# A change to a kernel

A Trainium2 kernel in raw Bass. Each change is traced through the code before it is run; then its result is given, and at the end why.

## The kernel

This version passes the check below. Parts that the changes do not touch are left out, as marked.

~~~python
from contextlib import ExitStack
import numpy as np
import concourse.bass as bass
from concourse import mybir
ALU = mybir.AluOpType
ACT = mybir.ActivationFunctionType
AX = mybir.AxisListType.X
F32 = mybir.dt.float32
BF16 = mybir.dt.bfloat16
I32 = mybir.dt.int32
P = 128
NEG = -1.0e30
RING = 16
INNER = 8
COPIES = 16
ROWS = 72
UNITS = 5
GROUPS = 4
NU = UNITS * GROUPS
# ... lines 20 to 26 stand in the diff
ACT_AT = (dict(val=2, seed=1, xt=-6, qk0=-5, qk1=-2, out0=12, out1=1, rx=2, rexp=6, yt=4, ysq=12, zt=7, h0=8, h1=9, h2=10, h3=10, xb2=3, part0=4, half0=4, last0=6, part1=8, half1=9, last1=10, xar=-7, xa=1),
    dict(out1=0, rx=0, xb2=2, rexp=3, yt=4, zt=6, ysq=6, h0=6, h1=6, h2=7, h3=7, xa=3))
DVE_AT = (dict(norm0=-3, norm1=1, norm2=1, lg=2, top2=3, top2b=3, vsum=0, o0=1, o1=1, wo=4, ffn=13, astat=13, place=5, place2=6, tab0=6, tab1=6, tab2=9, ln=16, xstat=16, xb=19),
    dict(lg=1, top2=1, top2b=2, vsum=0, place=3, place2=3, tab0=4, tab1=17, tab2=21, o0=1, o1=2, wo=5, ffn=8, astat=9, ln=12, xstat=13, xb=15))
POOL_AT = (dict(far=9, yroot=11, aroot=14, xroot=19, sc0=5, sc1=10, sc2=13, sc3=17, sc4=22, sc5=22, sc6=23, sc7=23),
    dict(yroot=6, aroot=9, xroot=9, sc0=0, sc1=5, sc2=8, sc3=10, sc4=11, sc5=11, sc6=11, sc7=11))
WEIGHTS_AT = (14, 3)
FIRST = 24
EARLY = 40
TABLE_AT = 5
PADS_AT = 32
STEPS = 16
M1_USES = ("rx", "logits", "vsum", "o0", "o1", "yt", "wo", "zt", "h0", "h1", "h2", "h3", "ffn", "count")
ROUTE_USES = ("rx", "logits", "count")
def bucket_starts(buckets, max_distance):
    exact = buckets // 2
    d = np.arange(1, 4 * max_distance)
    big = exact + (np.log((d / exact).astype(np.float32)) / np.float32(np.log(max_distance / exact))
                   * (buckets - exact)).astype(np.int32)
    of = np.where(d < exact, d, np.minimum(big, buckets - 1))
    return [int(d[np.argmax(of >= r)]) for r in range(exact, buckets)]
def block_kernel(nc, x_d, ln1_d, wq_d, wk_d, wv_d, rel_d, scale_d, wo_d, ln2_d, w1_d, w2_d,
                 router_d, gate_d, up_d, down_d, out_d):
    NB, S, D = x_d.shape
    BUCKETS, H = rel_d.shape
    DH = D // H
    HID = w1_d.shape[1]
    E, I, _ = gate_d.shape
    T = S // P
    NT = NB * T
    NTOK = NB * S
    HC = HID // P
    IC = [(c * P, min(P, I - c * P)) for c in range((I + P - 1) // P)]
    REGION = NTOK + P
    DUMMY = E * REGION
    STILES = (2 * NTOK + E * (P - 1)) // P
    ROW = D + 2
# ... lines 64 to 71 stand in the diff
    cfar_d = nc.dram_tensor("cfar", [H, 1], F32)
    with ExitStack() as ctx:
        def sb(name, shape, dt=F32):
            return ctx.enter_context(nc.sbuf_tensor(name, shape, dt))
        def sem(name):
            return ctx.enter_context(nc.semaphore(name))
        X = sb("X", [P, NT, D])
        XA = sb("XA", [P, T, D])
        WALL0 = 22528
        arena = sb("arena", [P, WALL0 + E * WEXP])
        KS = arena[:, 0:4096].bitcast(BF16).rearrange("p (h t) -> p h t", h=H)
        QS = arena[:, 4096:8192].bitcast(BF16).rearrange("p (h t) -> p h t", h=H)
        TAB = arena[:, 8192:14336].rearrange("p (h c) -> p h c", h=H)
        V2 = [arena[:, at:at + 2048].rearrange("p (t c) -> p t c", t=T) for at in (WALL0, 14336)]
        V2F = [arena[:, at:at + 1024].rearrange("p (t c) -> p t c", t=2) for at in (WALL0 + 2048, 16384)]
        EB = [arena[:, 17408 + 1024 * u:17408 + 1024 * (u + 1)] for u in range(UNITS)]
        PP = arena[:, WALL0 + 3072:WALL0 + 4608].bitcast(BF16).rearrange("p (m c s) -> p m c s", m=2, c=3)
        QK = arena[:, WALL0 + 4608:WALL0 + 5632].rearrange("p (t c) -> p t c", t=T)
        SQ = arena[:, WALL0 + 5632:WALL0 + 6656].rearrange("p (t c) -> p t c", t=T)
        XAR = arena[:, WALL0 + 6656:WALL0 + 7168].rearrange("p (t c) -> p t c", t=T)
        XART = arena[:, WALL0 + 7168:WALL0 + 7680]
        WALL = arena[:, WALL0:WALL0 + E * WEXP]
        assert E * WEXP >= 7680
        WQKV = sb("WQKV", [P, 3 * D])
        WO = sb("WO", [P, D])
        W1 = sb("W1", [P, HID])
        W2 = sb("W2", [P, HC, D])
        RT = sb("RT", [P, E])
        LNW = sb("LNW", [P, 2])
        SCB = sb("SCB", [P, H])
        IDN = sb("IDN", [P, P])
# ... lines 103 to 116 left out
        RD = sb("RD", [P, T, H])
        YN = sb("YN", [P, T, D])
        YT = sb("YT", [P, S])
        Y = sb("Y", [P, T, D])
        VROW = sb("VROW", [1, D])
        ZT = sb("ZT", [P, S])
        H1T = sb("H1T", [P, HC, S])
        A = sb("A", [P, T, D])
        STP = sb("STP", [P, 2, T, 6])
        MVP = sb("MVP", [P, 2, T, 2])
        SSY = sb("SSY", [P, T])
        RZ = sb("RZ", [P, 4, T])
        NM = sb("NM", [P, 2, T])
        MH = sb("MH", [P, 2 * T])
        IDLE = sb("IDLE", [P, P])
        FEPS = sb("FEPS", [P, 1])
        FNW = sb("FNW", [P, 2, 2 * T])
        XBA = sb("XBA", [P, 2, T, 2, ROW])
        XB = [XBA[:, r] for r in range(2)]
        XBT = sb("XBT", [P, S])
        R = 2 * T
        LG = sb("LG", [P, R, E])
        LG2 = sb("LG2", [P, R, E])
        OH = sb("OH", [P, 2, R, E])
        EQ = sb("EQ", [P, R, E])
        REV = sb("REV", [P, R, E])
        MX = sb("MX", [P, 4, R])
        EX = sb("EX", [P, R, E + 1])
        MM = sb("MM", [P, R, E])
        TB = sb("TB", [P, E])
        POS = sb("POS", [P, R, E])
# ... lines 148 to 154 stand in the diff
        NTE = sb("NTE", [P, E], I32)
        NTF = sb("NTF", [P, 4, E])
        SIO = sb("SIO", [P, STILES])
        SRF = sb("SRF", [P, 2, STILES])
        SRI = sb("SRI", [P, 2, STILES], I32)
        rows = EB[UNITS - 1][0:H, :]
        BR, CMR, RB = rows[:, 0:3 * P], rows[:, 3 * P:4 * P], rows[:, 4 * P:4 * P + BUCKETS]
        CMW = EB[UNITS - 1][:, 3 * P:4 * P]
        GM, SCP = rows[:, 5 * P:5 * P + 1], rows[:, 5 * P + 1:5 * P + 2]
        CF = sb("CF", [P, H])
        WRAW = OS[:, :, :].rearrange("p a b -> p (a b)")[:, 0:3 * D]
        W1R = OS[:, :, :].rearrange("p a b -> p (a b)")[:, 3 * D:3 * D + HID]
        SCM = sb("SCM", [P, 2, max(FIRST, EARLY - FIRST, STILES - EARLY), E])
        XGA = sb("XGA", [P, INNER * ROW])
        YSA = sb("YSA", [P, INNER * D])
        XGB = arena[:, 8192:8192 + (RING - INNER) * ROW]
        YSB = arena[:, 8192 + (RING - INNER) * ROW:8192 + (RING - INNER) * (ROW + D)]
        XG = [a[:, ROW * r:ROW * (r + 1)] for a, n in ((XGA, INNER), (XGB, RING - INNER)) for r in range(n)]
        YS = [a[:, D * r:D * (r + 1)] for a, n in ((YSA, INNER), (YSB, RING - INNER)) for r in range(n)]
# ... lines 174 to 179 stand in the diff
        MOE0 = 4 * 2 * I
        XGT = [arena[:, MOE0 + P * r:MOE0 + P * (r + 1)] for r in range(2)]
        SGB = [arena[:, MOE0 + 2 * P + NIC * P * r:MOE0 + 2 * P + NIC * P * (r + 1)] for r in range(2)]
        HTB = [arena[:, MOE0 + 2 * P + NIC * P * (2 + r):MOE0 + 2 * P + NIC * P * (3 + r)] for r in range(2)]
        assert MOE0 + 2 * P + 4 * NIC * P <= 8192
        SC = ctx.enter_context(nc.psum_tensor("SC", [P, 2, 1024], F32))
        CMB = SC[:, :, :].rearrange("p a b -> p (a b)").rearrange("p (h c) -> p h c", h=H)
        OA = ctx.enter_context(nc.psum_tensor("OA", [P, 512], F32))
        M0 = ctx.enter_context(nc.psum_tensor("M0", [P, 512], F32))
        M1S = [ctx.enter_context(nc.psum_tensor(f"M1{r}", [P, 512], F32)) for r in range(2)]
        x_in = [sem(f"x_in{i}") for i in range(4)]
        w_in = sem("w_in")
        rel_in = sem("rel_in")
        w2_in = sem("w2_in")
        const_rdy = sem("const_rdy")
        wq_rdy = sem("wq_rdy")
        bias_rows = sem("bias_rows")
        bias_dram = sem("bias_dram")
        bias_in = [sem("bias_in0"), sem("bias_in1")]
        cm_full = sem("cm_full")
        tab_raw = sem("tab_raw")
        tab_exp = sem("tab_exp")
        tab_rdy = sem("tab_rdy")
        v2_const = sem("v2_const")
        var_rdy = sem("var_rdy")
        rseed_rdy = sem("rseed_rdy")
        st_rdy = sem("st_rdy")
        xa_rdy = sem("xa_rdy")
        dve_step = sem("dve_step")
        pool_step = sem("pool_step")
        xar_rdy = sem("xar_rdy")
        m0_full, m0_free = sem("m0_full"), sem("m0_free")
        rest_full = sem("rest_full")
        nib_rdy = sem("nib_rdy")
        m1_full, m1_free = [sem("m1_full0"), sem("m1_full1")], [sem("m1_free0"), sem("m1_free1")]
        v2f_rdy = sem("v2f_rdy")
        ss_rdy = sem("ss_rdy")
        rs_rdy = sem("rs_rdy")
        seed_rdy = sem("seed_rdy")
        qk_norm = sem("qk_norm")
        part1_rdy = sem("part1_rdy")
        part2_rdy = sem("part2_rdy")
        parts_out = [sem("parts_out0"), sem("parts_out1")]
        kq_in = [sem("kq_in0"), sem("kq_in1")]
        kq_first = sem("kq_first")
        qk_done = sem("qk_done")
        exp_done = sem("exp_done")
        mul_dve, mul_pool = sem("mul_dve"), sem("mul_pool")
        pv_done = sem("pv_done")
        o_out = sem("o_out")
        yn_rdy = sem("yn_rdy")
        ssy_rdy = sem("ssy_rdy")
        yroot_rdy = sem("yroot_rdy")
        a_stat = sem("a_stat")
        a_rstd = sem("a_rstd")
        x1_stat = sem("x1_stat")
        x1_rstd = sem("x1_rstd")
        xb_rdy = sem("xb_rdy")
        xb2_rdy = sem("xb2_rdy")
        route_d = sem("route_d")
        route_e = sem("route_e")
        route_m = sem("route_m")
        route_w = sem("route_w")
# ... lines 243 to 249 stand in the diff
        stg_in = [sem(f"stg_in{i}") for i in range(NST)]
        wt_full, wt_free = sem("wt_full"), sem("wt_free")
        xg_in = [sem(f"xg_in{i}") for i in range(RING)]
        xt_full, xt_rdy = sem("xt_full"), sem("xt_rdy")
        wsel_rdy = sem("wsel_rdy")
        gate_full, up_full, sg_rdy, h_rdy = sem("gate_full"), sem("up_full"), sem("sg_rdy"), sem("h_rdy")
        y_full, ys_rdy = sem("y_full"), sem("ys_rdy")
        ys_out = [sem(f"ys_out{i}") for i in range(RING)]
        yt_in = [sem(f"yt_in{b}") for b in range(NB)]
        sum_full = sem("sum_full")
        f_stat, f_rstd, f_ln = sem("f_stat"), sem("f_rstd"), sem("f_ln")
        f_out = [sem("f_out0"), sem("f_out1")]
        f_seed, f_sum = sem("f_seed"), sem("f_sum")
        out_done = [sem("out_done0"), sem("out_done1")]
        assert EARLY * P <= 2 * (NTOK - 2 * S) - E * (P - 1)
        assert FIRST * P <= 2 * (NTOK - 4 * S) - E * (P - 1)
        block = ctx.enter_context(nc.Block())
        x_v = x_d.rearrange("b (i p) d -> p (b i) d", p=P)
        out_v = out_d.rearrange("b (i p) d -> p (b i) d", p=P)
        N_W, N_REL, N_W2 = 5, 3, 4
        HX = NT // 4
        HG = H // GROUPS
        USES0 = 6
        def uses(body):
            return sorted((k for k in M1_USES if (body % 2 and 3 <= body <= NB + 1 if k == "count" else
                                                  2 <= body <= NB + 1 if k in ROUTE_USES else 1 <= body <= NB)),
                          key=PE_AT[body >= NB].get)
        def use1(body, k):
            return sum(len(uses(c)) for c in range(body)) + uses(body).index(k)
        def bank1(body, k):
# ... lines 280 to 296 left out
        assert len(SUMS) == NB
# ... lines 298 to 310 left out
        assert HIGH * P // I * WEXP >= 4608
# ... lines 312 to 321 left out
        def copy_lot(copy, i):
            todo = []
            for j, blk in enumerate(lots[i]):
# ... lines 325 to 364 left out
        def weights_offset(eng, s):
            return eng.value_load(SRI[0:1, 1, s:s + 1], min_val=0, max_val=(E - 1) * WEXP)
        @block.sync
        def _(sp):
# ... lines 369 to 371 left out
            with nc.allow_non_contiguous_dma(reason="small vectors"):
                sp.dma_start(LNW[:, 0:1], ln1_d.rearrange("(h a) -> h a", a=1)).then_inc(w_in, 16)
                sp.dma_start(LNW[:, 1:2], ln2_d.rearrange("(h a) -> h a", a=1)).then_inc(w_in, 16)
                for n, w in enumerate((wq_d, wk_d, wv_d)):
                    sp.dma_start(WRAW[:, n * D:(n + 1) * D], w).then_inc(w_in, 16)
                sp.dma_start(RB[:, :], rel_d.rearrange("r h -> h r")).then_inc(rel_in, 16)
                sp.dma_start(SCP[:, :], scale_d.rearrange("(h a) -> h a", a=1)).then_inc(rel_in, 16)
                sp.dma_start(NWB[:, 0:H], bass.AP(scale_d.tensor, scale_d.offset, [[0, P], [1, H]])).then_inc(rel_in, 16)
                for i in range(1, 4):
                    load_x(i)
                sp.dma_start(W1R, w1_d).then_inc(w2_in, 16)
                sp.dma_start(W2[:, :, :], w2_d.rearrange("(c p) n -> p c n", p=P)).then_inc(w2_in, 16)
                sp.dma_start(RT[:, :], router_d.rearrange("e h -> h e")).then_inc(w2_in, 16)
                sp.dma_start(WO[:, :], wo_d).then_inc(w2_in, 16)
            sp.wait_ge(bias_rows, 1)
            with nc.allow_non_contiguous_dma(reason="broadcasts"):
                sp.dma_start(toe_d.ap()[:, :, 0:3 * P], BR.unsqueeze(1).broadcast_to([H, COPIES, 3 * P])).then_inc(bias_dram, 16)
                sp.dma_start(cfar_d.ap(), BR[:, 3 * P - 1:3 * P]).then_inc(bias_dram, 16)
                sp.wait_ge(bias_dram, 32)
                sp.dma_start(CF[:, :], bass.AP(cfar_d, 0, [[0, P], [1, H]])).then_inc(bias_in[0], 16)
            def load_bias(half):
                h0 = H // 2 * half
                for k in range(0, P, COPIES):
                    sp.dma_start(TAB[k:k + COPIES, h0:h0 + H // 2, P:3 * P],
                                 bass.AP(toe_d, P - k + h0 * PITCH * COPIES, [[PITCH - 1, COPIES], [PITCH * COPIES, H // 2], [1, 2 * P]])
                                 ).then_inc(bias_in[half], 16)
            load_bias(0)
            wrows = [w.rearrange("e i h -> (e i) h").rearrange("(n p) h -> p n h", p=P) for w in (gate_d, up_d)]
            def stage(i):
                if i >= NST:
                    sp.wait_ge(wt_full, i - NST + 1)
                kind, a, c = lots[i][0]
                k = len(lots[i])
                if kind == "gu":
                    dst = WST[i % NST][:, 0:P * k].rearrange("p (n h) -> p n h", h=P)
                    sp.dma_start(dst, wrows[a][:, c:c + k, :]).then_inc(stg_in[i % NST], 16)
                else:
                    sp.dma_start(WST[i % NST][:, 0:I], down_d[a]).then_inc(stg_in[i % NST], 16)
# ... lines 410 to 415 stand in the diff
                    sp.wait_ge(m0_free, USES0 * b + 5 + m)
                    sp.dma_start(parts_d.ap()[r, m].rearrange("c p t -> p c t"), PP[:, m, :, :]).then_inc(parts_out[m], 16)
                def rows(h0, n, done):
                    at = 2 * r * 3 * P * S + h0 * S
                    sp.wait_ge(parts_out[0], 16 * (b + 1))
                    for c in range(3):
                        sp.dma_start(QS[24 * c:24 * c + 24, h0:h0 + n, :],
                                     bass.AP(parts_d, at + c * P * S, [[H * S, DH], [0, 3], [1, n * S]])
                                     ).then_inc(done, 16)
                    sp.wait_ge(parts_out[1], 16 * (b + 1))
                    for c in range(3):
                        sp.dma_start(KS[24 * c:24 * c + 24, h0:h0 + n, :],
                                     bass.AP(parts_d, at + 3 * P * S, [[H * S, DH], [P * S, 3], [1, n * S]])
                                     ).then_inc(done, 16)
                for half in range(2):
                    if b == NB - 1 and half:
                        for i in range(NHI, NHI + 4):
                            stage(i)
                    if b > 0:
                        sp.wait_ge(qk_done, NU * (b - 1) + NU // 2 * (half + 1))
                    if b == 0 and half == 0:
                        rows(0, HG, kq_first)
                        rows(HG, HG, kq_in[0])
                        load_bias(1)
# ... lines 440 to 453 stand in the diff
                    sp.wait_ge(mul_pool, by_pool)
                if s >= RING:
                    sp.wait_ge(ys_out[r], 16 * it)
                sp.dma_start(XG[r][:, :], slots_d.ap()[bass.ds(row, P), :]).then_inc(xg_in[r], 16)
            sp.wait_ge(table_rdy, 1)
            sp.wait_ge(wt_full, NWT)
            for r in range(2):
                sp.wait_ge(scattered[r], 16 * (NT - 4 * T))
            for s in range(EARLY):
                if s == FIRST:
                    sp.wait_ge(table_rdy, 2)
                    for r in range(2):
                        sp.wait_ge(scattered[r], 16 * (NT - 2 * T))
                load(s, s % RING, s // RING)
                if s == PADS_AT:
# ... lines 469 to 485 stand in the diff
                store(sp, b)
            for r in range(2):
                sp.wait_ge(out_done[r], 16 * NB // 2)
        @block.tensor
        def _(pe):
            def take0(b, k):
                if USES0 * b + k > 0:
                    pe.wait_ge(m0_free, USES0 * b + k)
            def take1(body, k):
                if use1(body, k) > 1:
                    pe.wait_ge(free1(body, k), use1(body, k) // 2)
            def turn4(bank, src):
                for t in range(T):
                    mm = pe.transpose(bank[:, P * t:P * (t + 1)], src[:, t, :], IDN[:, :])
                return mm
            def keep_busy(n, bank=M1S[1]):
                for _ in range(n):
                    pe.matmul(bank[:, 0:2 * P], IDN[:, :], IDN[:, :].unsqueeze(1).broadcast_to([P, 2, P]), start=True, stop=True)
            def pre_xt(b):
                take0(b, 0)
                pe.wait_ge(xar_rdy, b + 1)
                turn4(M0, XAR).then_inc(m0_full, 1)
            def pre_qk(b, i):
                take0(b, 1 + i)
                if b == 0 and i == 0:
                    pe.wait_ge(wq_rdy, 1)
                for k in range(2):
                    t = 2 * i + k
                    mm = pe.matmul(M0[:, 2 * D * k:2 * D * (k + 1)], XART[:, P * t:P * (t + 1)], WQKV[:, 0:2 * D], start=True, stop=True)
                mm.then_inc(m0_full, 1)
            def pre_val(b):
                take0(b, 3)
                for t in range(T):
                    mm = pe.matmul(M0[:, D * t:D * (t + 1)], XART[:, P * t:P * (t + 1)], WQKV[:, 2 * D:3 * D], start=True, stop=True)
                mm.then_inc(m0_full, 1)
            def pre_turn(b, m):
                take0(b, 4 + m)
                pe.wait_ge(qk_norm, b + 1)
                for t in range(T):
                    mm = pe.matmul(M0[:, P * t:P * (t + 1)], QK[:, t, D * m:D * (m + 1)], IDN[:, :], is_transpose=True,
# ... lines 526 to 534 left out
            def peel(b, m, k):
                pe.wait_ge((part1_rdy, part2_rdy)[k], 2 * b + m + 1)
                if b == 0 and m == 0 and k == 0:
                    pe.wait_ge(nib_rdy, 1)
# ... lines 539 to 608 left out
            def on_m1(body, k):
# ... lines 610 to 619 left out
                elif k == "vsum":
                    mm = pe.matmul(M1[0:1, 0:P], XSUM[:, b:b + 1], WQKV[:, 2 * D:3 * D], start=True, stop=True)
# ... lines 622 to 641 left out
                elif k == "rx":
                    pe.wait_ge(xb_rdy, b + 1)
                    for t in range(T):
                        mm = pe.transpose(M1[:, P * t:P * (t + 1)], XB[b % 2][:, t, 0, 0:D], IDN[:, :])
# ... lines 646 to 658 left out
            def weights(i):
# ... lines 660 to 664 left out
                for j, (kind, a, c) in enumerate(lots[i]):
# ... lines 666 to 668 left out
            def xt(s, r, nload):
                pe.wait_ge(xg_in[r % RING], nload)
                pe.wait_ge(xt_rdy, s)
                pe.transpose(M0[:, 0:P], XG[r % RING][:, 0:D], IDN[:, :]).then_inc(xt_full, 1)
            def gu(s, r):
                pe.wait_ge(wsel_rdy, s + 1)
                if s + 1 == STILES:
                    pe.wait_ge(xt_rdy, s + 1)
                for m in range(2):
                    for c, (i0, n) in enumerate(IC):
# ... lines 679 to 681 left out
            def down(s, r, off):
# ... lines 683 to 685 left out
                for c, (i0, n) in enumerate(IC):
                    mm = pe.matmul(OA[:, 0:P], HTB[r % 2][0:n, P * c:P * (c + 1)],
                                   WALL[0:n, bass.ds(off + 2 * I + P * c, P)], start=c == 0, stop=c == NIC - 1)
# ... lines 689 to 691 left out
            def step(s, r, it):
                if s + 1 < STILES:
                    xt(s + 1, r + 1, 16 * (it + 1 + (r + 1) // RING))
                if s < STILES:
# ... lines 696 to 698 left out
            def early(s):
                if s == 0:
# ... lines 701 to 704 left out
                    pe.transpose(M0[:, 0:P], XG[0][:, 0:D], IDN[:, :]).then_inc(xt_full, 1)
# ... lines 706 to 710 left out
            pe.wait_ge(const_rdy, 1)
# ... lines 712 to 769 left out
            for s in range(EARLY, STILES + 1):
# ... lines 771 to 778 left out
        def _(act):
# ... lines 780 to 863 left out
            def evac_y(s, r):
                act.wait_ge(y_full, s + 1)
                act.activation(YS[r % RING], OA[:, 0:P], ACT.Copy, scale=XG[r % RING][:, D:D + 1]).then_inc(ys_rdy, 1)
            def step(s, r):
                if s + 1 < STILES:
                    evac_x(s + 1, r + 1)
                if s < STILES:
# ... lines 871 to 897 left out
            for b in range(NB + 2):
                at = ACT_AT[b >= NB]
                for n in positions(b):
# ... lines 901 to 924 left out
                    for k, name in enumerate(("xt", "qk0", "qk1")):
# ... lines 926 to 945 left out
                    if b >= 2 and n == at["xb2"]:
                        act.wait_ge(xb_rdy, b - 1)
                        x2 = XB[b % 2]
                        act.activation(x2[:, :, 1, 0:D], x2[:, :, 0, 0:D], ACT.Copy).then_inc(xb2_rdy, 1)
# ... lines 950 to 956 left out
            for s in range(EARLY, STILES + 1):
# ... lines 958 to 984 left out
        def _(dve):
            steps = [0]
            def link(ins):
                steps[0] += 1
                ins.then_inc(dve_step, 1)
                dve.wait_ge(dve_step, steps[0])
# ... lines 991 to 1016 left out
            for m in range(2):
                new = WQKV[:, D * m:D * (m + 1)].rearrange("p (d a b j) -> p a b j d", a=2, b=2, j=4)
                old = WRAW[:, D * m:D * (m + 1)].rearrange("p (a j b d) -> p a b j d", a=2, b=2, j=4)
                for a in range(2):
                    dve.tensor_scalar(new[:, a], old[:, a], LNW[:, 0:1], None, ALU.mult)
            dve.tensor_scalar(WQKV[:, 2 * D:3 * D], WRAW[:, 2 * D:3 * D], LNW[:, 0:1], None, ALU.mult).then_inc(wq_rdy, 1)
# ... lines 1023 to 1128 left out
            def shares(b):
# ... lines 1130 to 1134 left out
                dve.tensor_copy(XBA[:, :, :, 0, D], w)
                dve.tensor_tensor(XBA[:, :, :, 1, D], w, EX[:, :, E].rearrange("p (r t) -> p r t", r=2), ALU.mult).then_inc(route_w, 1)
# ... lines 1137 to 1141 left out
                                       TB[:, :].unsqueeze(1).broadcast_to([P, R, E]), ALU.add))
                dve.tensor_tensor(TB[:, :], TB[:, :], M1[:, R * E:(R + 1) * E], ALU.add).then_inc(free1(b + 2, "count"), 1)
                link(dve.tensor_tensor(PSEL[:, :, :, :], OH[:, :, :, :], POS[:, :, :].unsqueeze(1).broadcast_to([P, 2, R, E]), ALU.mult))
                dve.wait_ge(*drained(b + 2, "count"))
                link(dve.tensor_reduce(POSF[:, :, :], PSEL[:, :, :, :], AX, ALU.add))
                if q >= 2:
                    for r in range(2):
                        dve.wait_ge(scattered[r], 16 * 2 * T * (q - 1))
                dve.tensor_copy(IDX[q % 2][:, :, :], POSF[:, :, :]).then_inc(idx_rdy, 1)
                dve.wait_ge(idx_rdy, q + 1)
            def expert_tiles(last):
                link(dve.tensor_tensor(NTF[:, 0, :], TB[:, :], EROW[:, :], ALU.subtract))
                link(dve.tensor_scalar(NTE[:, :], NTF[:, 0, :], float(P - 1) if last else 0.0, None, ALU.add))
                link(dve.tensor_scalar(NTE[:, :], NTE[:, :], 7, None, ALU.logical_shift_right))
                link(dve.tensor_copy(NTF[:, 0, :], NTE[:, :]))
                link(dve.tensor_tensor(NTF[:, 0, :], NTF[:, 0, :], AE[:, 0:E], ALU.subtract))
                dve.tensor_tensor_scan(NTF[:, 1, :], ONES[:, 0:E], NTF[:, 0, :], 0.0, ALU.mult, ALU.add)
                link(dve.tensor_tensor(NTF[:, 2, :], AE[:, 1:E + 1], AE[:, 0:E], ALU.subtract))
                link(dve.tensor_tensor(NTF[:, 2, :], NTF[:, 2, :], NTF[:, 0, :], ALU.subtract))
                dve.tensor_scalar(NTF[:, 3, 0:1], AE[:, 0:1], float(P), None, ALU.mult)
                link(dve.tensor_scalar(NTF[:, 2, :], NTF[:, 2, :], float(P), float(REGION), ALU.mult, ALU.add))
            def past_starts(n):
                sh = [P, n, E]
                past, up = SCM[:, 0, 0:n], SCM[:, 1, 0:n]
                link(dve.tensor_tensor(past, SIO[:, 0:n].unsqueeze(2).broadcast_to(sh),
                                       NTF[:, 1, :].unsqueeze(1).broadcast_to(sh), ALU.is_ge))
                link(dve.tensor_tensor(up, past, NTF[:, 2, :].unsqueeze(1).broadcast_to(sh), ALU.mult))
            def slot_table(s0, n):
                past, up = SCM[:, 0, 0:n], SCM[:, 1, 0:n]
                row, exp = SRF[:, 0, s0:s0 + n], SRF[:, 1, s0:s0 + n]
                dve.tensor_reduce(row, up, AX, ALU.add)
# ... lines 1173 to 1179 stand in the diff
                dve.tensor_tensor(AE[:, 0:1], AE[:, 0:1], NTF[:, 1, 0:1], ALU.add)
                link(dve.tensor_tensor(NTF[:, 0, 1:E], NTF[:, 1, 1:E], NTF[:, 1, 0:E - 1], ALU.subtract))
                link(dve.tensor_tensor(AE[:, 1:E], AE[:, 1:E], NTF[:, 0, 1:E], ALU.add))
            def hidden(s, r):
                dve.wait_ge(sg_rdy, s + 1)
                dve.wait_ge(up_full, s + 1)
                for k, c0, c1 in CHUNKS:
                    ins = dve.tensor_tensor(HTB[r % 2][0:k, c0:c1], SGB[r % 2][0:k, c0:c1], SC[0:k, r % 2, 512 + c0:512 + c1],
                                            ALU.mult)
                ins.then_inc(h_rdy, 1)
            def select(s):
                if s in (FIRST, EARLY):
                    dve.wait_ge(table_rdy, 2 if s == FIRST else 3)
                dve.tensor_copy(WSEL[s % 4], WALL[:, bass.ds(weights_offset(dve, s), 2 * I)]).then_inc(wsel_rdy, 1)
            def step(s, r):
                if s + 2 < STILES:
                    select(s + 2)
                hidden(s, r)
            dve.memset(AE[:, :], 0.0)
            x_moments(T, HX)
            dve.wait_ge(x_in[1], 16)
            x_moments(HX, 2 * HX)
            norm_sums(0)
            norm_roots(0)
            norm_apply(0)
            for i in range(2, 4):
                dve.wait_ge(x_in[i], 16)
                x_moments(HX * i, HX * (i + 1))
            x_variances(T, NT)
            x_roots(1, T, NT)
            def raw_table(half, cm):
# ... lines 1211 to 1222 left out
            dve.wait_ge(const_rdy, 1)
# ... lines 1224 to 1228 left out
            for b in range(NB + 2):
                at = DVE_AT[b >= NB]
                for n in positions(b):
# ... lines 1232 to 1269 left out
                    if b == NB + 1 and n == at["tab1"]:
                        past_starts(STILES - EARLY)
                    if b == NB + 1 and n == at["tab2"]:
                        slot_table(EARLY, STILES - EARLY)
                    if 1 <= b <= NB:
# ... lines 1275 to 1292 left out
                        if n == at["xb"]:
# ... lines 1294 to 1296 left out
                            for t in range(T):
                                last = dve.tensor_scalar(XB[c % 2][:, t, 0, 0:D], X[:, T * c + t, :], MVP[:, 1, t, 0:1],
# ... lines 1299 to 1307 left out
            for s in range(EARLY, STILES):
# ... lines 1309 to 1329 left out
            add_pair(NB - 1)
            moments(NB - 2)
            moments(NB - 1)
            residual(OUT_VECTOR[0])
            pair = slice(T * (NB - 2), T * NB)
            y, a, u = RSR[:, 0, pair], NWC[:, 0:2 * T], NWA[:, 0:2 * T]
            dve.wait_ge(f_stat, NB)
            link(dve.tensor_scalar(a, MV[:, pair, 1], LN_EPS, None, ALU.add))
            dve.wait_ge(f_seed, NB)
            link(dve.tensor_tensor(u, y, y, ALU.mult))
            link(dve.scalar_tensor_tensor(u, u, -0.5, a, ALU.mult, ALU.mult))
            link(dve.scalar_tensor_tensor(y, u, 1.5, y, ALU.add, ALU.mult))
            dve.scalar_tensor_tensor(NM0[:, 0, pair], MV[:, pair, 0], -1.0, y, ALU.mult, ALU.mult).then_inc(f_rstd, 1)
            for t in range(T):
                i = T * (NB - 1) + t
                last = dve.tensor_scalar(FY[NB - 1][:, 0, t, :], FY[NB - 1][:, 0, t, :], MV[:, i, 0:1], RSR[:, 0, i:i + 1],
                                         ALU.subtract, ALU.mult)
            link(last)
            x1 = X[:, T * (NB - 1):T * NB, :]
            dve.tensor_tensor(x1, x1, FY[NB - 1][:, 0], ALU.add).then_inc(f_out[0], 1)
            for b in OUT_VECTOR[2:]:
                residual(b)
        @block.gpsimd
        def _(pool):
            steps = [0]
            def link(ins):
                steps[0] += 1
                ins.then_inc(pool_step, 1)
                pool.wait_ge(pool_step, steps[0])
            pool.memset(IDN[:, :], 0.0)
            pool.memset(TRI[:, :], 1.0)
# ... lines 1361 to 1367 stand in the diff
            pool.affine_select(out=IDN[:, :], in_=IDN[:, :], compare_op=ALU.not_equal, fill=1.0, base=0,
                               pattern=[[-1, P]], channel_multiplier=1)
            pool.affine_select(out=TRI[:, :], in_=TRI[:, :], compare_op=ALU.is_gt, fill=0.0, base=0,
                               pattern=[[1, P]], channel_multiplier=-1)
# ... lines 1372 to 1384 stand in the diff
                    pool.wait_ge(tab_exp, 1)
                if b >= 2:
                    pool.wait_ge(pv_done, 12 * (b - 1))
                for t in range(2):
                    last = pool.tensor_tensor(V2F[b % 2][:, t, :].rearrange("p (h s) -> p h s", h=H),
                                              V2[b % 2][:, t, :].rearrange("p (h s) -> p h s", h=H),
                                              CF[:, :].unsqueeze(2).broadcast_to([P, H, 32]), ALU.mult)
                last.then_inc(v2f_rdy, 1)
            def inv_root(k, src, scale, eps, done):
                link(pool.tensor_scalar(RZ[:, k, :], src, scale, eps, ALU.mult, ALU.add))
                pool.tensor_tensor(RZ[:, k, :], RZ[:, k, :], MH[:, 0:T], ALU.pow).then_inc(done, 1)
            def scatter(b, t):
                r = b % 2
                if t == 0:
                    pool.wait_ge(xb2_rdy, b + 1)
                    pool.wait_ge(xb_rdy, b + 1)
                    pool.iota(XB[r][:, :, :, D + 1].bitcast(I32), pattern=[[1, T], [T, 2]], base=2 * S * b,
                              channel_multiplier=2 * T).then_inc(dest_rdy, 1)
                    pool.wait_ge(dest_rdy, b + 1)
                    pool.wait_ge(idx_rdy, b // 2 + 1)
                    pool.wait_ge(route_w, b // 2 + 1)
                for k in range(2):
                    if b >= NB - 4:
                        pause()
                    pool.indirect_dma_start(out=slots_d.ap(), out_offset=bass.IndirectOffsetOnAxis(ap=IDX[b // 2 % 2][:, k, T * r + t:T * r + t + 1], axis=0),
                                            in_=XB[r][:, t, k, :], in_offset=None).then_inc(scattered[r], 16)
# ... lines 1411 to 1422 stand in the diff
            for b in range(NB + 2):
                at = POOL_AT[b >= NB]
                for n in positions(b):
                    g, u = divmod(n, UNITS)
                    if b < NB and (u == 3 or u == 1 and not takes(b, g)):
                        pool.wait_ge(exp_done, NU * b + n + 1)
                        if b == 0 and n == NU // 2 + 1:
                            pool.wait_ge(tab_rdy, 2)
                        if u == 1:
                            mul_first(pool, g, 1).then_inc(mul_pool, 1)
                        else:
                            for i in mul_mid(pool, g, 1):
                                i.then_inc(mul_pool, 1)
                    if 1 <= due(PRE["far"], b, n) < NB:
                        far_values(due(PRE["far"], b, n))
                    if 1 <= b <= NB:
                        c = b - 1
                        if n == at["yroot"]:
                            pool.wait_ge(ssy_rdy, c + 1)
                            inv_root(0, SSY[:, :], 1.0 / D, RMS_EPS, yroot_rdy)
                        if n == at["aroot"]:
                            pool.wait_ge(a_stat, c + 1)
                            inv_root(1, MVP[:, 0, :, 1], 1.0, LN_EPS, a_rstd)
                        if n == at["xroot"]:
                            pool.wait_ge(x1_stat, c + 1)
                            inv_root(2, MVP[:, 1, :, 1], 1.0, LN_EPS, x1_rstd)
                    for body in (b - 1, b):
                        if body % 2 and body >= 3:
                            for k in range(2 * T):
                                if n + NU * (b - body) == POOL_AT[body >= NB][f"sc{k}"]:
                                    scatter(body - 3 + k // T, k % T)
# ... lines 1454 to 1456 left out
            for s in range(EARLY - 1, STILES):
# ... lines 1458 to 1489 left out
def kernel(**inputs):
# ... lines 1491 to 1494 left out
    for name in _INS:
        a = np.ascontiguousarray(inputs[name])
        arrays[f"in_{name}"] = a
        args.append(nc.dram_tensor(f"in_{name}", a.shape, mybir.dt.from_np(a.dtype), kind="ExternalInput").ap())
    x = inputs['L0_attn_x']
    out = nc.dram_tensor("out", x.shape, mybir.dt.from_np(np.dtype(x.dtype)), kind="ExternalOutput")
# ... lines 1501 to 1503 left out
~~~

## The check

Each version is built for the chip and then run in the instruction-level simulator with its race detector on. The run must end, and the outputs must be finite and agree with the reference within bounds. A version can fail by a data race, a semaphore race, a deadlock, NaN or inf, wrong values, a read of memory that it has not written, or a refusal by the build. The simulator fills memory that was never written with NaN and refuses most reads of bytes that still belong to an earlier tile.

## Change 1, to the kernel above

~~~diff
--- before.py
+++ after.py
@@ -20,7 +20,6 @@
 LN_EPS = 1e-5
 RMS_EPS = 1e-6
 KQ_EPS = 1e-6
-NO_ROW = 1 << 20
 RSQRT_SEED = float(0x5F3759DF)
 PE_AT = (dict(val=1, turn0=4, turn1=8, xt=-5, qk0=-4, qk1=-2, rx=3, logits=4, vsum=1, o0=3, o1=3, yt=5, wo=6, zt=7, h0=8, h1=9, h2=10, h3=10, ffn_a=12, ffn=13, count=6, peel00=5, peel01=6, peel10=9, peel11=10),
     dict(rx=0, logits=1, vsum=0, count=3, o0=1, o1=2, yt=3, wo=5, zt=6, h0=7, h1=7, h2=7, h3=7, ffn_a=8, ffn=8))
@@ -64,8 +63,12 @@
     WEXP = 2 * I + len(IC) * P
     starts = bucket_starts(BUCKETS, 128)
     assert (S, D, DH, T, H) == (512, P, 8, 4, 16)
-    slots_d = nc.dram_tensor("slots", [(E * REGION + P), ROW], F32)
-    ytok_d = nc.dram_tensor("ytok", [2 * NTOK, D], F32)
+    UNUSED = STILES - 2 * NTOK // P
+    LAST_ROW = DUMMY + (UNUSED - 1) * P
+    assert UNUSED <= E
+    slots_d = nc.dram_tensor("slots", [E * REGION + E * P, ROW], F32)
+    pads_d = nc.dram_tensor("pads", [E * P, ROW], F32)
+    ytok_d = nc.dram_tensor("ytok", [2 * NTOK + 2 * E * P, D], F32)
     parts_d = nc.dram_tensor("parts", [2, 2, 3, P, S], BF16)
     PITCH = 3 * P + COPIES + 1
     toe_d = nc.dram_tensor("toe", [H, COPIES, PITCH], F32)
@@ -148,7 +151,6 @@
         PSEL = sb("PSEL", [P, 2, R, E])
         POSF = sb("POSF", [P, 2, R])
         IDX = [sb(f"IDX{r}", [P, 2, R], I32) for r in range(2)]
-        PADX = sb("PADX", [P, ROW])
         PADI = sb("PADI", [P, E], I32)
         EROW = sb("EROW", [P, E])
         AE = sb("AE", [P, E + 1])
@@ -174,6 +176,7 @@
         WSX = sb("WSX", [P, 3 * 512])
         WST = [a[:, 512 * k:512 * (k + 1)] for a, n in ((YSA, 2), (XGA, 2), (WSX, 3)) for k in range(n)]
         NST = len(WST)
+        PADV = [a[:, 0:E * ROW].rearrange("p (e c) -> p e c", c=ROW) for a in (XGA, WSX)]
         NIC = len(IC)
         CHUNKS = [(P, 0, P * (NIC - 1)), (IC[-1][1], P * (NIC - 1), P * NIC)]
         WSEL = [arena[:, 2 * I * r:2 * I * (r + 1)] for r in range(4)]
@@ -243,7 +246,7 @@
         idx_rdy = sem("idx_rdy")
         dest_rdy = sem("dest_rdy")
         scattered = [sem("scattered0"), sem("scattered1")]
-        dummy_out = sem("dummy_out")
+        dummy_rdy, dummy_out = sem("dummy_rdy"), sem("dummy_out")
         pad_rdy = sem("pad_rdy")
         pad_out = sem("pad_out")
         table_rdy = sem("table_rdy")
@@ -410,6 +413,7 @@
             def stack(b):
                 r = b % 2
                 if b == NB - 1:
+                    sp.wait_ge(dummy_out, 32)
                     for i in range(NHI):
                         stage(i)
                 for m in range(2):
@@ -440,14 +444,15 @@
                     else:
                         rows(2 * HG * half, 2 * HG, kq_in[half])
             stack(0)
-            sp.wait_ge(const_rdy, 1)
-            sp.dma_start(slots_d.ap()[DUMMY:DUMMY + P, :], PADX[:, :]).then_inc(dummy_out, 16)
+            sp.wait_ge(dummy_rdy, 2)
+            for table, v in zip((pads_d.ap(), slots_d.ap()[DUMMY:DUMMY + E * P, :]), PADV):
+                sp.dma_start(table.rearrange("(e p) c -> p e c", p=P), v).then_inc(dummy_out, 16)
             for b in range(1, NB):
                 stack(b)
             for i in range(NHI + 4, NWT):
                 stage(i)
             def load(s, r, it):
-                row = sp.value_load(SRI[0:1, 0, s:s + 1], min_val=0, max_val=DUMMY)
+                row = sp.value_load(SRI[0:1, 0, s:s + 1], min_val=0, max_val=LAST_ROW)
                 if s == INNER:
                     by_dve, by_pool = muls(NB - 1, GROUPS)
                     sp.wait_ge(mul_dve, by_dve)
@@ -469,17 +474,17 @@
                     sp.wait_ge(pad_rdy, 1)
                 if PADS_AT <= s < PADS_AT + E:
                     row = sp.value_load(PADI[0:1, s - PADS_AT:s - PADS_AT + 1], min_val=0, max_val=DUMMY)
-                    sp.dma_start(slots_d.ap()[bass.ds(row, P), :], PADX[:, :]).then_inc(pad_out, 16)
+                    e = s - PADS_AT
+                    sp.dma_start(slots_d.ap()[bass.ds(row, P), :], pads_d.ap()[P * e:P * (e + 1), :]).then_inc(pad_out, 16)
             sp.wait_ge(table_rdy, 3)
             for r in range(2):
                 sp.wait_ge(scattered[r], 16 * NT)
             sp.wait_ge(pad_out, 16 * E)
-            sp.wait_ge(dummy_out, 16)
             for s in range(EARLY, STILES):
                 load(s, s % RING, s // RING)
             for r in range(RING):
                 sp.wait_ge(ys_out[r], 16 * len(range(r, STILES, RING)))
-            yt_v = ytok_d.ap().rearrange("(b p k t) d -> b p (k t d)", p=P, k=2, t=T)
+            yt_v = ytok_d.ap()[0:2 * NTOK, :].rearrange("(b p k t) d -> b p (k t d)", p=P, k=2, t=T)
             for b in range(NB):
                 sp.dma_start(FY[b].rearrange("p k t d -> p (k t d)"), yt_v[b]).then_inc(yt_in[b], 16)
             for b in (0, 1, 3, 2, 4, 7, 5, 6):
@@ -1173,7 +1178,7 @@
                 link(dve.tensor_reduce(exp, past, AX, ALU.add))
                 link(dve.scalar_tensor_tensor(row, SIO[:, 0:n], float(P), row, ALU.mult, ALU.add))
                 link(dve.tensor_scalar(row, row, NTF[:, 3, 0:1], None, ALU.add))
-                dve.tensor_scalar(SRI[:, 0, s0:s0 + n], row, float(DUMMY), None, ALU.min)
+                dve.tensor_scalar(SRI[:, 0, s0:s0 + n], row, float(LAST_ROW), None, ALU.min)
                 dve.tensor_scalar(SRI[:, 1, s0:s0 + n], exp, float(E - 1), float(WEXP), ALU.min, ALU.mult).then_inc(table_rdy, 1)
             def used_tiles(n):
                 link(dve.tensor_scalar(NTF[:, 1, :], NTF[:, 1, :], float(n), None, ALU.min))
@@ -1361,7 +1366,6 @@
             pool.memset(ONES[:, :], 1.0)
             pool.memset(FEPS[:, :], LN_EPS)
             pool.memset(MH[:, :], -0.5)
-            pool.memset(PADX[:, :], 0.0)
             pool.iota(EROW[:, :], pattern=[[REGION, E]], base=0, channel_multiplier=0, allow_small_or_imprecise_dtypes=True)
             pool.iota(REV[:, :, :], pattern=[[0, R], [-1, E]], base=E, channel_multiplier=0, allow_small_or_imprecise_dtypes=True)
             link(pool.iota(SIO[:, :], pattern=[[1, STILES]], base=0, channel_multiplier=0, allow_small_or_imprecise_dtypes=True))
@@ -1372,13 +1376,18 @@
             link(pool.memset(NIB[:, :], 0.0))
             pool.affine_select(out=NIB[:, :], in_=NIB[:, :], compare_op=ALU.not_equal, fill=-1.0, base=0,
                                pattern=[[-1, P]], channel_multiplier=1).then_inc(nib_rdy, 1)
-            pool.iota(PADX[:, D + 1:D + 2].bitcast(I32), pattern=[[0, 1]], base=NO_ROW, channel_multiplier=0).then_inc(const_rdy, 1)
+            pool.wait_ge(nib_rdy, 1)
+            pool.memset(IDLE[:, :], 0.0).then_inc(const_rdy, 1)
             for r in range(2):
                 link(pool.memset(V2[r][:, :, :], 0.0))
                 v = V2[r].rearrange("p t (n s) -> p t n s", s=64)
                 pool.memset(v[:, :, :, 8:16], 1.0)
                 pool.memset(v[:, :, :, 56:64], 1.0).then_inc(v2_const, 1)
             pool.wait_ge(v2_const, 2)
+            for k, v in enumerate(PADV):
+                link(pool.memset(v, 0.0))
+                pool.iota(v[:, :, D + 1].bitcast(I32), pattern=[[P, E]], base=2 * NTOK + k * E * P, channel_multiplier=1
+                          ).then_inc(dummy_rdy, 1)
             def far_values(b):
                 pool.wait_ge(m0_free, USES0 * b + 4)
                 if b == 0:
@@ -1411,12 +1420,10 @@
             def pause():
                 link(pool.memset(IDLE[:, :], 0.0))
             def put(s, r):
-                pause()
                 pool.wait_ge(ys_rdy, s + 1)
                 pool.indirect_dma_start(out=ytok_d.ap(),
                                         out_offset=bass.IndirectOffsetOnAxis(ap=XG[r][:, D + 1:D + 2].bitcast(I32), axis=0),
-                                        in_=YS[r], in_offset=None, bounds_check=2 * NTOK - 1, oob_is_err=False
-                                        ).then_inc(ys_out[r], 16)
+                                        in_=YS[r], in_offset=None).then_inc(ys_out[r], 16)
             far_values(0)
             pool.wait_ge(tab_rdy, 1)
             PRE = POOL_AT[0]
~~~

### Trace

1. Hunks in order.
 - `NO_ROW` goes.
 - `UNUSED`, `LAST_ROW` and an assert are added. `slots_d` grows to E*REGION+E*P rows, `pads_d` [E*P, ROW] is new, and `ytok_d` gains 2*E*P rows.
 - `PADX` goes. `PADV` aliases the first E*ROW columns of `XGA` and `WSX`. Semaphore `dummy_rdy` is added.
 - SP: `stack(NB-1)` waits `dummy_out` 32. After `stack(0)` it waits `dummy_rdy` 2 and issues two DMAs in place of the PADX store. `max_val` becomes LAST_ROW. The pad DMA source becomes `pads_d`. The late `dummy_out` wait goes, and `yt_v` is sliced.
 - DVE: the clamp in `slot_table` becomes LAST_ROW.
 - Pool: the PADX memset and iota go. A `nib_rdy` wait and an IDLE memset carrying `const_rdy` come in, then the PADV fills. `put` loses `pause()` and the bounds check.

2. Sizes. The tuple `(0, 1, 3, 2, 4, 7, 5, 6)` gives NB=8, so NT=32, NTOK=4096, REGION=4224. E is not printed. With E=8, STILES=(8192+1016)//128=71, UNUSED=71-64=7, and the assert holds. In general UNUSED=floor(E*127/128), which is below E. PADV needs E*130 columns: 1040 of XGA's INNER*ROW=1040, and 1040 of WSX's 1536. Both fit exactly or with room, and the rearrange by c=130 divides. SBUF shrinks by PADX's 520 bytes.

3. Can an unused tile address a row outside `slots_d`? For the last table, s counts from EARLY. With all experts past, the sum gives E*REGION + P*(AE[E]-AE[0]) - P*remaining, then `NTF[:, 3, 0:1]` adds P*AE[0]. AE[E] stays 0 from the memset, since `used_tiles` touches only 0:E. The row is DUMMY + P*(global s - total tiles). Total tiles is at least 8192/128=64, so the largest offset is (70-64)*128=768, equal to LAST_ROW-DUMMY. The load ends at DUMMY+896, inside DUMMY+1024. The float values near 34,560 are exact. The bound on `value_load` matches the clamp.

4. Are those rows written first? The second DMA of the zip writes `slots_d.ap()[DUMMY:DUMMY + E * P, :]` from WSX. Its wait moved: `sp.wait_ge(dummy_out, 32)` in `stack(7)` precedes every `load` on the same sequencer. Two DMAs share the semaphore with 16 each, so an intermediate value would prove nothing, but only the full 32 is awaited. The removed later wait of 16 is therefore subsumed. `pads_d` is read by the pad DMAs at s=32 onward, after the same wait.

5. Who fills the source? Pool does `link(pool.memset(v, 0.0))`, which waits for completion, then the iota over column D+1 with pattern [[128, E]]. The out view is [P, E] at stride 130, bitcast between two 4-byte types, the form used in `scatter`. Each iota adds 1 to `dummy_rdy`, so 2 requires both. Trip k=0 gives 8192+128e+p up to 9215; k=1 gives 9216 up to 10239. `ytok_d` has 8192+2048=10240 rows. Column D is zero, as before.

6. Does anything else touch XGA or WSX in that window? The WST slots in XGA and WSX are first written by `stage(0..NHI-1)` in `stack(7)`, after the new wait, by when both DMAs have finished reading. XG[0..7] loads come later still. Hidden lines could hold other aliases; no printed line shows an earlier user.

7. Could the new waits form a cycle? SP reaches `wait_ge(dummy_rdy, 2)` after `stack(0)`. Pool reaches the second iota after only `pool_step`, `nib_rdy` and `v2_const`, all raised by Pool itself, and before `far_values(0)`, which waits on `m0_free`. No SP action is needed. `dummy_out` 32 follows two issued DMAs. The chain is acyclic.

8. `const_rdy`. It previously rode on a Pool iota after the IDN, TRI and ONES writes; now it rides on the IDLE memset behind `wait_ge(nib_rdy, 1)`. The GPSIMD reference in the Trainium skill warns that consecutive Pool instructions do not synchronise the cores. Each core nevertheless does its shares in turn, and an instruction completes only once all eight signal, so completion of the NIB select covers every core's earlier TRI and IDN shares. `nib_rdy` reaches 1 once; PE's wait on it is not disturbed. IDLE's only other printed writer is `pause` on the same engine, behind many links.

9. Shapes of the DMAs. `table.rearrange("(e p) c -> p e c", p=P)` is [128, 8, 130] on the DRAM side and v is [128, 8, 130] in SBUF; dim 0 alone carries partitions. The pad DMA is DRAM to DRAM, 128x130 to 128x130, F32 without a cast, issued from SP. It is legal.

10. Pad placement. A pad block starts at an expert's final count, at most 4096 within a region of 4224, so it ends within that region. The last tile of expert e takes at most 127 pad rows, all from block e. Early tiles hold only full rows: the two asserts at `EARLY` and `FIRST` bound that. The pad's target rows and its ordering behind `pad_rdy` and `pad_out` are unchanged.

11. Is `put` safe without the bounds check? Real rows carry destinations 2S*b + 8p + t + 4k, at most 8191. Pads lie in 8192..9215 and dummy tiles in 9216..10239. None exceeds 10239. Duplicates within one indirect DMA would be a hazard, and 16 of these may be in flight. Each real destination occurs once. Pads are distinct by e and p, and only one tile per expert touches block e. Unused tiles take different 128-row blocks, where the former clamp to DUMMY made them read the same rows. No two puts write the same `ytok` row. The extra rows are never read, because `yt_v` slices 0:8192, which is 8*128*2*4.

12. Did `pause()` in `put` order anything? It was a linked memset of IDLE placed before `wait_ge(ys_rdy, s + 1)`. The index column XG[r] is covered because ACT's evacuation reads XG[r] after PE waited `xg_in`, and YS[r] is covered by `ys_rdy`. Reuse of either buffer is held by `ys_out[r]` in `load`. IDLE is not an input of the DMA. The pause supplied delay only; the earlier scatters (b below NB-4) also run without it. Pool's outer loop around `put` is left out.

13. Names removed: no remaining printed line uses `PADX` or `NO_ROW`.

14. Weighing. The riskiest new access is the fill and read of XGA/WSX before the weight staging, closed by `sp.wait_ge(dummy_out, 32)` ahead of `stage(i)`. Next is the unbounded scatter, closed by the 10,240-row count of `ytok_d`. No fault follows from the printed lines. The forecast is a pass, with residual risk in hidden aliases.

Verdict before the run: it passes the check (chance of passing: 88 in 100).

### Result

The version passed the check. It also gave the right result on a Trainium2 chip.

## Why change 1 passed

A near version failed with a data race:

~~~text
RaceCondition: Single-core race (core 0)
WRITE(ytok) without proper synchronization with prior op WRITE(ytok) that updates ys_out10 to 48, but this WRITE only waited on ys_out10 >= 32. Both are SDMA packets (numbered per (queue, engine) ring, over the whole run, in the order their producers registered them): prior is packet #106 on SWDGE queue 0 (qPoolDynamic) engine 8; current is packet #109 on SWDGE queue 0 (qPoolDynamic) engine 8: same ring (engine 8), but no packet from #106 up to (not including) #109 carries DMB or WB, and a bit on the later packet itself orders nothing before it. Remedy: DMB or WB on the earlier packet (or one  [cut]
[cut]
~~~

From that version to this one (the hunks that bear on the fault; 4 others are left out):

~~~diff
--- before.py
+++ after.py
@@ -64,6 +64,10 @@
     starts = bucket_starts(BUCKETS, 128)
     assert (S, D, DH, T, H) == (512, P, 8, 4, 16)
-    slots_d = nc.dram_tensor("slots", [(E * REGION + P), ROW], F32)
-    ytok_d = nc.dram_tensor("ytok", [2 * NTOK + P, D], F32)
+    UNUSED = STILES - 2 * NTOK // P
+    LAST_ROW = DUMMY + (UNUSED - 1) * P
+    assert UNUSED <= E
+    slots_d = nc.dram_tensor("slots", [E * REGION + E * P, ROW], F32)
+    pads_d = nc.dram_tensor("pads", [E * P, ROW], F32)
+    ytok_d = nc.dram_tensor("ytok", [2 * NTOK + 2 * E * P, D], F32)
     parts_d = nc.dram_tensor("parts", [2, 2, 3, P, S], BF16)
     PITCH = 3 * P + COPIES + 1
@@ -174,4 +177,5 @@
         WST = [a[:, 512 * k:512 * (k + 1)] for a, n in ((YSA, 2), (XGA, 2), (WSX, 3)) for k in range(n)]
         NST = len(WST)
+        PADV = [a[:, 0:E * ROW].rearrange("p (e c) -> p e c", c=ROW) for a in (XGA, WSX)]
         NIC = len(IC)
         CHUNKS = [(P, 0, P * (NIC - 1)), (IC[-1][1], P * (NIC - 1), P * NIC)]
@@ -440,6 +445,7 @@
                         rows(2 * HG * half, 2 * HG, kq_in[half])
             stack(0)
-            sp.wait_ge(const_rdy, 1)
-            sp.dma_start(slots_d.ap()[DUMMY:DUMMY + P, :], PADX[:, :]).then_inc(dummy_out, 16)
+            sp.wait_ge(dummy_rdy, 2)
+            for table, v in zip((pads_d.ap(), slots_d.ap()[DUMMY:DUMMY + E * P, :]), PADV):
+                sp.dma_start(table.rearrange("(e p) c -> p e c", p=P), v).then_inc(dummy_out, 16)
             for b in range(1, NB):
                 stack(b)
@@ -447,5 +453,5 @@
                 stage(i)
             def load(s, r, it):
-                row = sp.value_load(SRI[0:1, 0, s:s + 1], min_val=0, max_val=DUMMY)
+                row = sp.value_load(SRI[0:1, 0, s:s + 1], min_val=0, max_val=LAST_ROW)
                 if s == INNER:
                     by_dve, by_pool = muls(NB - 1, GROUPS)
@@ -469,10 +475,10 @@
                 if PADS_AT <= s < PADS_AT + E:
                     row = sp.value_load(PADI[0:1, s - PADS_AT:s - PADS_AT + 1], min_val=0, max_val=DUMMY)
-                    sp.dma_start(slots_d.ap()[bass.ds(row, P), :], PADX[:, :]).then_inc(pad_out, 16)
+                    e = s - PADS_AT
+                    sp.dma_start(slots_d.ap()[bass.ds(row, P), :], pads_d.ap()[P * e:P * (e + 1), :]).then_inc(pad_out, 16)
             sp.wait_ge(table_rdy, 3)
             for r in range(2):
                 sp.wait_ge(scattered[r], 16 * NT)
             sp.wait_ge(pad_out, 16 * E)
-            sp.wait_ge(dummy_out, 16)
             for s in range(EARLY, STILES):
                 load(s, s % RING, s // RING)
@@ -1173,5 +1179,5 @@
                 link(dve.scalar_tensor_tensor(row, SIO[:, 0:n], float(P), row, ALU.mult, ALU.add))
                 link(dve.tensor_scalar(row, row, NTF[:, 3, 0:1], None, ALU.add))
-                dve.tensor_scalar(SRI[:, 0, s0:s0 + n], row, float(DUMMY), None, ALU.min)
+                dve.tensor_scalar(SRI[:, 0, s0:s0 + n], row, float(LAST_ROW), None, ALU.min)
                 dve.tensor_scalar(SRI[:, 1, s0:s0 + n], exp, float(E - 1), float(WEXP), ALU.min, ALU.mult).then_inc(table_rdy, 1)
             def used_tiles(n):
@@ -1372,5 +1377,6 @@
             pool.affine_select(out=NIB[:, :], in_=NIB[:, :], compare_op=ALU.not_equal, fill=-1.0, base=0,
                                pattern=[[-1, P]], channel_multiplier=1).then_inc(nib_rdy, 1)
-            pool.iota(PADX[:, D + 1:D + 2].bitcast(I32), pattern=[[0, 1]], base=2 * NTOK, channel_multiplier=1).then_inc(const_rdy, 1)
+            pool.wait_ge(nib_rdy, 1)
+            pool.memset(IDLE[:, :], 0.0).then_inc(const_rdy, 1)
             for r in range(2):
                 link(pool.memset(V2[r][:, :, :], 0.0))
@@ -1379,4 +1385,8 @@
                 pool.memset(v[:, :, :, 56:64], 1.0).then_inc(v2_const, 1)
             pool.wait_ge(v2_const, 2)
+            for k, v in enumerate(PADV):
+                link(pool.memset(v, 0.0))
+                pool.iota(v[:, :, D + 1].bitcast(I32), pattern=[[P, E]], base=2 * NTOK + k * E * P, channel_multiplier=1
+                          ).then_inc(dummy_rdy, 1)
             def far_values(b):
                 pool.wait_ge(m0_free, USES0 * b + 4)
~~~

The riskiest point is `put` with no bounds check. Every row of a tile now goes to `ytok`, and up to RING=16 indirect DMAs can be outstanding with nothing ordering one against another. The version holds only because no two puts name the same row.

In the near version the pad index was `pattern=[[0, 1]], base=2 * NTOK, channel_multiplier=1`. Every pad block and the single DUMMY block therefore held 8192+p. Two partly filled tiles, or two unused ones clamped to DUMMY, could write the same row. The message reports this as WRITE(ytok) against WRITE(ytok): the prior write takes `ys_out10` to 48, while the current one had waited only for 32. The prior write is thus the third put of slot 10, s=42. The later tile is not named; likely both carry pad rows or are unused. Sharing ring engine 8 did not help, in agreement with the DMA skill page: an earlier descriptor on one queue need not have finished writing.

Here `pattern=[[P, E]], base=2 * NTOK + k * E * P` gives expert pads 8192..9215 and unused tiles 9216..10239. The clamp at `LAST_ROW` gives each unused tile its own 128-row block, and `pads_d` gives each expert its own. The deciding rule comes from the message and that page: unordered writes must be disjoint.

The trace in hindsight. The forecast was right. Step 11 decided it: real rows end at 7168+1016+7=8191, pads fill 8192..9215, unused tiles 9216..10239, and `ytok_d` has 8192+2048=10240 rows. Step 3 supports it: with E=8, STILES is 71, UNUSED is 7 and the largest offset is 6*128=768. Step 6 left hidden aliases of `XGA` and `WSX` open, and step 10 took the left-out computation of `PADI` as unchanged; the clean run with the race detector showed no conflict from either. Step 12's reading of `pause()` as delay only fits both the simulator and the chip run.

To carry over. When skipped out-of-bounds rows of an indirect scatter become real writes to spill rows, list every destination index across all scatters that may be in flight and check that they are disjoint, because one queue or ring does not order their writes.
